# A change to a kernel

A Trainium2 kernel in raw Bass. Each change is traced through the code before it is run; then its result is given, and at the end why.

## The inputs

From the reference program:

~~~python
kernel_name = 'mk_conv_seq_d2_conv_nchw192_r2_380ab9'
~~~

The reference program's inputs, by name, type and shape:

~~~text
x: float32 [8, 96, 32, 32]
L0_conv_W_in: float32 [96, 384]
L0_conv_conv_w: float32 [192, 1, 4]
L0_conv_conv_b: float32 [192]
L0_conv_W_x: float32 [192, 38]
L0_conv_W_dt: float32 [6, 192]
L0_conv_b_dt: float32 [192]
L0_conv_A_log: float32 [192, 16]
L0_conv_D: float32 [192]
L0_conv_W_out: float32 [192, 96]
L0_conv_ln_g: float32 [96]
L0_conv_ln_b: float32 [96]
L1_conv_ln_g: float32 [96]
L1_conv_ln_b: float32 [96]
L1_conv_W_in: float32 [96, 384]
L1_conv_conv_w: float32 [192, 4]
L1_conv_conv_b: float32 [192]
L1_conv_W_xproj: float32 [192, 38]
L1_conv_W_dt: float32 [6, 192]
L1_conv_b_dt: float32 [192]
L1_conv_A_log: float32 [192, 16]
L1_conv_D: float32 [192]
L1_conv_W_out: float32 [192, 96]
~~~

## The kernel

This version passes the check below. Parts that the changes do not touch are left out, as marked.

~~~python
import itertools
import numpy as np
import concourse.bass as bass
from concourse import mybir
from contextlib import ExitStack
B, C, H, W = 8, 96, 32, 32
T = H * W
DI = 2 * C
NS = 16
RANK = C // 16
TAPS = 4
P = 128
DM = DI - P
PAIRS = B // 2
HALF = T // 2
BIG = 1.0e34
EPS = 1e-5
ROWS, FWD, BWD = "rows", "fwd", "bwd"
LAYER = {ROWS: 0, FWD: 1, BWD: 1}
TILES = 3
B_ROWS = 2 * NS
SPLIT_ROWS = B_ROWS + 2 * RANK
C_AT = 64
X_ROWS = C_AT + 2 * NS
DT_TERMS = ((0, 0), (0, 1), (1, 0), (1, 1), (0, 2), (2, 0))
# ... lines 26 to 32 stand in the diff
B_LEAD = 6
BY_POOL = {ROWS: (2, 8, 13, 17, 19, 23, 26, 30, 31, 37, 47),
           FWD: (3, 7, 9, 11, 13, 15, 16, 17, 20, 25, 27, 31, 42),
# ... lines 36 to 46 stand in the diff
for _layer in range(2):
    _cols["w_xr", _layer] = (_at, DI)
    _at += DI
    _cols["taps", _layer] = (_at, TAPS * DI)
    _at += TAPS * DI
for _layer in range(2):
# ... lines 53 to 66 stand in the diff
    for u in range(6):
        out.append((at["xr"][u], "xr_first", u))
        out.append((at["xr"][u] + 1, "xr", u))
        out.append((at["xr"][u] + 2, "silu", u))
# ... lines 71 to 85 stand in the diff
            out.append((at["z"][u] + 1, "gate", u))
    return [(s, name, kind, pair, i) for s, name, i in sorted(out, key=lambda x: x[0])]
def fills_post(kind, pair, at=None):
    t = at or POST[kind]
    out = [(t["gated"][k], "gated", k) for k in range(TILES)]
    out += [(t["w_out"][c], "w_out", c) for c in range(4)]
    if kind == ROWS:
        out += [(t["centre"][c], "centre", c) for c in range(4)]
        out += [(t["var"][c], "var", c) for c in range(8)]
        out += [(t["log"][i], "log", i) for i in range(4)]
        out += [(t["rstd"][i], "rstd", i) for i in range(4)]
        out += [(t["norm"][i], "norm", i) for i in range(4)]
# ... lines 98 to 120 stand in the diff
    def item(kind, pair, *fills):
        slots = [[] for _ in range(STEPS)]
        for f in fills:
            for s, *job in f:
                slots[s].append(tuple(job))
        return {"kind": kind, "pair": pair, "slots": slots}
    def alone(*fills):
# ... lines 128 to 165 stand in the diff
        part["step"] = step
        if part["kind"]:
            step += STEPS
        for slot in part["slots"]:
# ... lines 170 to 176 left out
def build_program(nc, x, wpack, out):
    f32, bf16 = mybir.dt.float32, mybir.dt.bfloat16
    ALU, ACT = mybir.AluOpType, mybir.ActivationFunctionType
    PARTS = plan()
    ITEMS = [p for p in PARTS if p["kind"]]
    ALL_STEPS = STEPS * len(ITEMS)
    with ExitStack() as ctx:
        sb = lambda name, shape, dt=f32: ctx.enter_context(nc.sbuf_tensor(name, shape, dt))
# ... lines 185 to 192 stand in the diff
        w_conv = sb("w_conv", [C, 2, TAPS, DI])
# ... lines 194 to 206 stand in the diff
        b_centre = sb("b_centre", [C, 1])
        w_sum = sb("w_sum", [P, 2])
        ring = sb("ring", [P, RING, T])
        c_ring = sb("c_ring", [P, C_RING, T])
# ... lines 211 to 217 stand in the diff
        b_rows = nc.dram_tensor("b_rows", (2, 2, NS, T), f32, kind="Internal").ap()
        c_rows = nc.dram_tensor("c_rows", (2, 2, NS, T), f32, kind="Internal").ap()
# ... lines 220 to 231 stand in the diff
            return ROWS if pair == PAIRS - 1 else FWD
        yv_of = lambda kind, pair, k: yv[y_name(kind, pair)][:, k, :]
        sz_of = lambda kind, pair, k: sz[y_name(kind, pair)][:, k, :]
# ... lines 235 to 245 stand in the diff
        produced = [sem(f"bank_produced_{i}") for i in range(2)]
        evacuated = [sem(f"bank_evacuated_{i}") for i in range(2)]
        K = {n: {k: sem(f"{n}_{k}") for k in LAYER} for n in (
            "skip_done", "hi_done", "mid_ready", "c_cut", "hi_ready", "bc_loaded", "dt_loaded",
            "dt_exp", "dt_logged", "dt_added", "set_ready")}
        u_done = sem("u_done_rows")
        th_ready = sem("tanh_ready")
        gated_done = {k: sem(f"gated_done_{k}") for k in (ROWS, BWD)}
        x_loaded = [sem(f"x_loaded_{i}") for i in range(2)]
        out_stored, logged, rstd_done, norm_done = sem("out_stored"), sem("logged"), sem("rstd_done"), sem("norm_done")
        affine_done, s_split, s_sums = sem("affine_done"), sem("w_dt_split"), sem("w_sums")
        unit_of = {j[:4]: j[4] for p in PARTS for slot in p["slots"] for j in slot}
        by_pool = [g % STEPS in BY_POOL[ITEMS[g // STEPS]["kind"]] for g in range(ALL_STEPS)]
        pool_steps = [g for g in range(ALL_STEPS) if by_pool[g]]
# ... lines 260 to 274 stand in the diff
        made = {"silu": "xr", "gate": "z"}
        takes = lambda name: "xr_first" if name in ("xr", "silu") else "z" if name == "gate" else name
        def unit_for(name, kind, pair, i):
            return unit_of[takes(name), kind, pair, i]
        def landed(eng, name, kind, pair, *which):
            last = {}
            for i in which:
                u = unit_for(name, kind, pair, i)
# ... lines 283 to 294 stand in the diff
        def step_at(g):
            it = ITEMS[g // STEPS]
            s = g % STEPS
            return it["kind"], it["pair"], s // NS, s % NS
        def walk(order, job, LEAD=LEAD, **phases):
            for n, part in enumerate(PARTS):
                if not part["kind"]:
                    for j in part["slots"][0]:
                        job(*j)
                    continue
                g0 = part["step"]
                if n and not PARTS[n - 1]["kind"]:
                    for phase in order:
                        if phase in LEAD:
                            for g in range(LEAD[phase]):
                                phases[phase](g0 + g)
                for s in range(STEPS):
                    for phase in order:
                        if phase == "jobs":
                            for j in part["slots"][s]:
                                job(*j)
                        elif phase in LEAD:
                            if s + LEAD[phase] < STEPS or PARTS[n + 1]["kind"]:
                                phases[phase](g0 + s + LEAD[phase])
                        else:
                            phases[phase](g0 + s)
        @block.sync
        def _(sp):
# ... lines 323 to 329 left out
            sp.dma_start(ring[0:DT_ROWS, 0:2, 0:3 * P],
                         wpack[0:DT_ROWS, _cols["w_dt", 0][0]:].rearrange("p (l c) -> p l c", l=2)).then_inc(s_w, 16)
            def job(name, kind, pair, i, unit, use):
                if name == "load":
                    dst = source(kind, pair)
                    if pair > 1:
                        if pair > 2:
                            landed(sp, "z", ROWS, pair - 1, 4, 5)
                        wait(sp, out_stored, 64 * (pair - 2))
# ... lines 339 to 399 stand in the diff
                kind, pair, k, n = step_at(g)
                if g % STEPS == 0:
                    pe.wait_ge(K["bc_loaded"][kind], BC_LOADS * (pair + 1))
                if by_pool[g]:
# ... lines 404 to 428 stand in the diff
                room(unit)
                for n, (w, m) in enumerate(terms):
                    last = nc.tensor.matmul(bank[0:rows, unit % 2, :], w, m, start=(n == 0), stop=(n == len(terms) - 1))
                last.then_inc(produced[unit % 2], 1)
            def convolve(unit, kind, pair, k, j, shifts):
                layer, src = LAYER[kind], source(kind, pair)
                if k < 2:
                    parts = [(0, P, k * 0, k)]
                else:
                    parts = [(b * DM, DM, P, b) for b in range(2)]
# ... lines 439 to 457 left out
            def job(name, kind, pair, i, unit, use):
# ... lines 459 to 486 left out
                    nc.tensor.matmul(bank[0:C, unit % 2, 0:1], col("centre")[0:C, :], col("ln")[0:C, 1:2],
                                     start=True, stop=True).then_inc(produced[unit % 2], 1)
# ... lines 489 to 496 left out
                elif name == "w_out":
                    pe.wait_ge(gated_done[kind], 3 * (pair + 1))
                    w, own = col("w_out", layer), slice(k * DM, (k + 1) * DM)
                    product(unit, C, [(w[:, 0:C], half(yv_of(kind, pair, k), j)),
                                      (w[own, C:2 * C], half(yv_of(kind, pair, 2), j)[own, :])])
                elif name == "centre":
                    pe.wait_ge(norm_done, 4 * pair + k + 1)
                    product(unit, C, [(w_centre[:, :], half(x1[:, k, :], j))])
                elif name == "var":
# ... lines 506 to 512 stand in the diff
            for layer in range(2):
# ... lines 514 to 523 stand in the diff
                m = dve_before[g]
                if m >= A_RING:
                    act.wait_ge(h_ready, dve_steps[m - A_RING] + 1)
                decay(g, a_ring[:, a_slot(g), :], a_ready)
            def look_ahead_psum(g):
                if g >= ALL_STEPS or not by_pool[g]:
                    return
                wait(act, h_ready, g - 1)
# ... lines 532 to 540 left out
            def empty(unit, last):
                last.then_inc(evacuated[unit % 2], 1)
            def job(name, kind, pair, i, unit, use):
# ... lines 544 to 546 left out
                if name == "xr":
# ... lines 548 to 554 left out
                    nc.scalar.activation(src, src, ACT.Tanh, bias=bias).then_inc(th_ready, 1)
                elif name == "skip" and kind != BWD:
                    landed(act, "silu", kind, pair, 2 * i, 2 * i + 1)
                    nc.scalar.activation(yv_of(kind, pair, i), xs[:, i, :], ACT.Identity,
                                         scale=sm[:, m_of(i), 6:7]).then_inc(K["skip_done"][kind], 1)
                elif name == "z":
                    src = full(unit)
                    table("exp_and_others")
                    nc.scalar.activation(half(sz_of(kind, pair, k), j), src, ACT.Copy)
# ... lines 564 to 593 stand in the diff
                elif name == "w_out":
                    src = full(unit)[0:C, :]
                    if kind == ROWS:
# ... lines 597 to 600 left out
                elif name == "centre":
                    src = full(unit)[0:C, :]
# ... lines 603 to 623 left out
        def _(dve):
            dve.wait_ge(s_w, 80)
            nc.vector.memset(eps[:, :], EPS)
            for layer in range(2):
                w = small[layer][:, :, 0:5]
                last = nc.vector.tensor_scalar(w, w, 0.5, None, ALU.mult)
            last.then_inc(s_halved, 1)
            def fold(layer):
                w_l = w_conv[:, layer, :, :]
                x_l = a_ring[0:C, 0:1, layer * DI:(layer + 1) * DI].to_broadcast([C, TAPS, DI])
                nc.vector.scalar_tensor_tensor(out=w_l, in0=w_l, scalar=0.5, in1=x_l, op0=ALU.mult, op1=ALU.mult).then_inc(s_taps, 1)
            fold(0)
# ... lines 636 to 647 stand in the diff
                    part = w_dt[:, layer, :, :].rearrange("p k c -> p (k c)")
                    masks = col("split")[0:DT_ROWS, :]
                    nc.vector.tensor_copy(hi, f).then_inc(s_split, 1)
                    dve.wait_ge(s_split, 4 * layer + 1)
                    nc.vector.scalar_tensor_tensor(out=f, in0=hi, scalar=masks[:, 0:1], in1=f, op0=ALU.mult, op1=ALU.add).then_inc(s_split, 1)
                    dve.wait_ge(s_split, 4 * layer + 2)
                    nc.vector.tensor_copy(hi, f).then_inc(s_split, 1)
                    dve.wait_ge(s_split, 4 * layer + 3)
                    nc.vector.scalar_tensor_tensor(out=part, in0=hi, scalar=masks[:, 1:2], in1=f, op0=ALU.mult, op1=ALU.add).then_inc(s_split, 1)
# ... lines 657 to 664 left out
                nc.vector.tensor_scalar(w_centre[:, :], col("centre")[0:C, :], col("ln")[0:C, 0:1], None, ALU.mult)
                dve.wait_ge(s_sums, 3)
                dve.wait_ge(s_nega, 2)
# ... lines 668 to 670 left out
                last = nc.vector.tensor_scalar(neg_a[:, :, :], neg_a[:, :, :], -1.0, None, ALU.mult)
                last.then_inc(s_const, 1)
            def look_ahead(g):
                if g >= ALL_STEPS:
                    return
# ... lines 676 to 685 stand in the diff
                if j == 0:
                    dve.wait_ge(K["skip_done"][kind], 3 * pair + k + 1)
                    if kind == FWD:
# ... lines 689 to 699 stand in the diff
                h = ring[:, g % RING, :]
                if by_pool[g]:
                    dve.wait_ge(a_in_psum, pool_before[g] + 1)
                    dve.wait_ge(b_made, pool_before[g] + 1)
                    a, b = b_ps[:, g % 2, :], b_ring[:, b_slot(g), :]
                else:
# ... lines 706 to 712 stand in the diff
                                             op0=ALU.mult, op1=ALU.add).then_inc(h_ready, 1)
            def take_last(g):
# ... lines 715 to 717 left out
            def job(name, kind, pair, i, unit, use):
# ... lines 719 to 735 left out
                elif name == "skip" and kind == BWD:
                    dve.wait_ge(K["skip_done"][FWD], 3 * pair + i + 1)
                    landed(dve, "silu", kind, pair, 2 * i, 2 * i + 1)
                    y = yv_of(kind, pair, i)
                    nc.vector.scalar_tensor_tensor(out=y, in0=xs[:, i, :], scalar=sm[:, m_of(i), 6:7], in1=y,
                                                   op0=ALU.mult, op1=ALU.add).then_inc(K["skip_done"][kind], 1)
                elif name == "split_hi":
# ... lines 743 to 753 stand in the diff
        @block.gpsimd
        def _(pool):
# ... lines 756 to 774 stand in the diff
                    if kind != ROWS:
                        nc.gpsimd.tensor_tensor(u, d, xs[:, i, :], ALU.mult).then_inc(K["set_ready"][kind], 1)
                        return
                    nc.gpsimd.tensor_tensor(u, d, xs[:, i, :], ALU.mult).then_inc(u_done, 1)
                    pool.wait_ge(u_done, 3 * pair + nth(i))
                    starts = d.rearrange("p (s t) -> p s t", t=W)[:, :, 0:1]
                    nc.gpsimd.memset(starts, BIG).then_inc(K["set_ready"][kind], 1)
                elif name == "gated":
                    pool.wait_ge(y_taken, 2 * (tile_of(kind, pair) + i + 1))
# ... lines 784 to 793 left out
def pack(inputs):
    wp = np.zeros((P, NCOL), np.float32)
    def put(name, layer, a, row=0, at=0):
        c = _cols[name, layer][0] + at
        wp[row:row + a.shape[0], c:c + a.shape[1]] = a
    for layer, pre in enumerate(("L0_conv_", "L1_conv_")):
        g = lambda n: np.asarray(inputs[pre + n])
        w_in, w_x, w_dt, w_out = g("W_in"), g("W_x" if layer == 0 else "W_xproj"), g("W_dt"), g("W_out")
# ... lines 802 to 806 left out
        for b in range(2):
# ... lines 808 to 810 left out
            for q in range(len(DT_TERMS)):
                put("w_dt", layer, w_dt[:, :P], RANK * (2 * q + b), b * P)
                put("w_dt", layer, w_dt[:, P:], RANK * (2 * q + b), 2 * P + b * DM)
        put("w_out", layer, w_out[:P])
# ... lines 815 to 826 stand in the diff
        for g in range(3):
            for n in range(NS):
                sel[(g * 2 + b) * NS + n, b, n] = 1.0
    split = np.zeros((DT_ROWS, 2), np.float32)
    for q, (_, g) in enumerate(DT_TERMS):
# ... lines 832 to 847 left out
~~~

## The check

Each version is built for the chip and then run in the instruction-level simulator with its race detector on. The run must end, and the outputs must be finite and agree with the reference within bounds. A version can fail by a data race, a semaphore race, a deadlock, NaN or inf, wrong values, a read of memory that it has not written, or a refusal by the build. The simulator fills memory that was never written with NaN and refuses most reads of bytes that still belong to an earlier tile. The race detector takes semaphore waits and drains, with what follows from them, as order. Queue order serves between TensorE's matmuls and transposes, except in the row-tile case below; on another engine it does not order a compute instruction's write after an earlier compute instruction's read, whatever the distance. It also counts as data races, when nothing orders them, two engines on one PSUM bank and 32-partition quadrant, reads included; two matmuls from different row tiles of one tiling mode into one bank and quadrant; and two Pool instructions in which different Q7 cores both read or both write the same 16 partitions, the cores being counted from each operand's start partition. A wait on an engine's compute instruction covers its earlier compute instructions. Most reads of SBUF or PSUM bytes last written under another tensor's name are refused, padding included.

## Change 1, to the kernel above

~~~diff
--- before.py
+++ after.py
@@ -26,7 +26,7 @@
 DT_ROWS = 2 * RANK * len(DT_TERMS)
 STEPS = TILES * NS
 RING = 6
-C_RING = 4
+C_RING = 3
 C_LEAD = 3
 A_RING = 2
 B_RING = 2
@@ -36,11 +36,11 @@
            BWD: (5, 7, 10, 11, 15, 16, 19, 21, 23, 27, 31, 33, 41, 43)}
 _cols, _at = {}, 0
 for _name, _n in [("w_z", DI), ("w_dbl", 3 * X_ROWS), ("w_out", 2 * C),
-                  ("small", 2 * 7), ("a_log", 2 * NS)]:
+                  ("small", 2 * 7), ("a_log", 3 * NS // 2)]:
     for _layer in range(2):
         _cols[_name, _layer] = (_at, _n)
         _at += _n
-for _name, _n in [("ident", P), ("mean", C), ("centre", C), ("sel", 2 * NS), ("split", 2), ("ln", 4)]:
+for _name, _n in [("stack", DM), ("mean", C), ("centre", C), ("sel", 2 * NS), ("split", 2), ("ln", 4)]:
     _cols[_name, None] = (_at, _n)
     _at += _n
 NKEPT = _at
@@ -53,14 +53,15 @@
     _cols["w_dt", _layer] = (_at, 3 * P)
     _at += 3 * P
 NCOL = _at
-PE_ORDER = ("ahead", "sum_0", "jobs", "sum_1")
+PE_ORDER = ("ahead", "sum", "jobs")
 ACT_ORDER = ("ahead_a2", "ahead_a", "jobs")
 SP_ORDER = ("ahead_b", "ahead_c", "jobs")
 POOL_ORDER = ("ahead_b", "product", "jobs")
 DVE_ORDER = ("take_0", "scan", "take_1", "ahead", "jobs", "last")
 LEAD = {"ahead": 1, "ahead_c": C_LEAD, "ahead_a": 2, "ahead_a2": 1, "ahead_b": 3}
 SP_LEAD = dict(LEAD, ahead_b=B_LEAD)
-SUM_LAG = 4
+SUM_LAG = 3
+TAKE_AT = 4
 def fills_prep(kind, pair, at=None):
     at = at or PREP
     out = []
@@ -71,15 +72,15 @@
     for k in range(TILES):
         out.append((at["skip"][k], "skip", k))
     for j in range(2):
-        for n, name in enumerate(("dbl", "split_hi", "split_mid", "split_lo")):
+        for n, name in enumerate(("dbl", "split_hi", "split_mid", "split_lo", "bc_in")):
             out.append((at["dbl"][j] + n, name, j))
-    out.append((at["dbl"][1] + 4, "bc_in", 0))
     for u in range(6):
         out.append((at["dt"][u], "dt", u))
     for k in range(TILES):
         out.append((at["exp"][k], "dt_exp", k))
         out.append((at["ln"][k], "dt_ln", k))
         out.append((at["u"][k], "u", k))
+        out.append((at["two"][k], "two", k))
     if kind != BWD:
         for u in range(6):
             out.append((at["z"][u], "z", u))
@@ -98,23 +99,26 @@
         out += [(t["affine"][i], "affine", i) for i in range(2)]
     return [(s, name, kind, pair, i) for s, name, i in sorted(out, key=lambda x: x[0])]
 PREP = dict(xr=(0, 2, 4, 6, 8, 10), skip=(14, 16, 16), dbl=(13, 16),
-            dt=(22, 23, 34, 34, 27, 26), exp=(26, 38, 31), ln=(30, 39, 33), u=(31, 42, 34),
-            z=(18, 20, 22, 24, 25, 28))
-POST = {ROWS: dict(gated=(2, 2, 7), w_out=(12, 13, 15, 17), var=(19, 20, 20, 21, 33, 34, 35, 35),
-                   log=(30, 30, 38, 39), rstd=(31, 31, 42, 44), norm=(31, 31, 43, 44), centre=(33, 33, 33, 34),
-                   affine=(44, 46)),
-        BWD: dict(gated=(0, 2, 4), w_out=(11, 12, 13, 14))}
-LATER = {"skip": (0, 1, 2), "dt": {4: 1, 5: 2, 2: 6, 3: 7},
-         "dt_exp": {2: 3, 1: 9}, "dt_ln": {2: 3, 1: 9}, "u": {2: 4, 1: 10}}
-LATER_Z = (8, 9, 10, 24, 30, 32)
-SECOND_ROWS = dict(xr=(12, 14, 16, 18, 20, 22), skip=(26, 28, 30),
-                   dbl=(25, 28), dt=(34, 35, 38, 39, 36, 37), exp=(36, 40, 38), ln=(37, 42, 39),
-                   u=(38, 43, 39), z=(36, 37, 39, 40, 41, 43))
-FAST_POST = dict(gated=(1, 2, 4), w_out=(6, 7, 9, 9), var=(7, 9, 9, 9, 17, 18, 20, 21), log=(9, 11, 20, 21),
-                 rstd=(11, 13, 22, 22), norm=(11, 13, 22, 24), centre=(14, 14, 16, 16), affine=(23, 26))
-FIRST_IMAGE = dict(xr=(28, 29, 31, 32, 34, 35), skip=(42, 43, 45),
-                   dbl=(38, 41), dt=(47, 48, 50, 52, 48, 49), exp=(49, 52, 51), ln=(51, 56, 51),
-                   u=(61, 63, 62), z=(1, 3, 5, 7, 9, 11))
+            dt=(22, 23, 34, 35, 50, 51), exp=(24, 36, 52), ln=(25, 37, 53), u=(26, 39, 55), two=(32, 48, 64),
+            z=(18, 20, 25, 26, 28, 30))
+POST = {ROWS: dict(gated=(2, 2, 8), w_out=(12, 13, 15, 17), var=(19, 20, 20, 21, 36, 37, 37, 38),
+                   log=(30, 30, 40, 40), rstd=(31, 31, 43, 44), norm=(31, 31, 43, 44), centre=(33, 33, 34, 34),
+                   affine=(45, 46)),
+        BWD: dict(gated=(0, 2, 8), w_out=(11, 12, 13, 14))}
+FIRST = dict(xr=(0, 1, 2, 3, 4, 5), skip=(48, 49, 50), dbl=(12, 13),
+             dt=(22, 23, 48, 48, 51, 52), exp=(24, 49, 53), ln=(25, 49, 53), u=(26, 50, 55), two=(27, 51, 64),
+             z=(56, 57, 58, 72, 78, 80))
+SECOND_ROWS = dict(xr=(12, 14, 16, 18, 20, 22), skip=(26, 28, 30), dbl=(25, 28),
+                   dt=(34, 35, 38, 39, 50, 51), exp=(36, 40, 52), ln=(37, 42, 53), u=(38, 43, 55), two=(39, 48, 64),
+                   z=(36, 37, 39, 40, 41, 43))
+FAST_POST = dict(gated=(1, 2, 8), w_out=(9, 10, 11, 12), var=(12, 12, 13, 13, 18, 18, 20, 21), log=(13, 14, 20, 21),
+                 rstd=(14, 15, 22, 22), norm=(14, 15, 22, 24), centre=(15, 15, 16, 17), affine=(23, 26))
+FIRST_IMAGE = dict(xr=(28, 29, 31, 32, 34, 35), skip=(42, 43, 45), dbl=(38, 41),
+                   dt=(47, 48.1, 97, 98, 101, 102), exp=(48.2, 99, 103), ln=(48.3, 99, 103), u=(48.4, 100, 104),
+                   two=(48.5, 101, 112), z=(99, 103, 104, 105, 107, 109))
+FIRST_BACK = dict(PREP, xr=(0, 2, 4, 6, 10, 12), skip=(16, 17, 18), dbl=(15, 18),
+                  dt=(23, 24, 34, 35, 50, 51), exp=(25, 36, 52), ln=(26, 37, 53), u=(27, 39, 55))
+SECOND_POST = dict(POST[ROWS], w_out=(14, 15, 17, 19), var=(21, 22, 23, 23, 36, 37, 37, 38))
 CONSTANTS = 18.5
 BANKED = {"constants", "xr_first", "z", "dbl", "dt", "w_out", "centre", "var"}
 def plan():
@@ -128,38 +132,37 @@
         jobs = sorted((x for f in fills for x in f), key=lambda x: x[0])
         return {"kind": None, "slots": [[tuple(x[1:]) for x in jobs]]}
     load = lambda pair, slot: [(slot, "load", ROWS, pair, 0)]
-    z_jobs = lambda fills, them: [x for x in fills if (x[1] in ("z", "gate")) == them]
-    now, later = load(0, -2) + load(1, -1) + [(CONSTANTS, "constants", ROWS, 0, 0)], []
-    first = dict(PREP, xr=(0, 1, 2, 3, 4, 5), dbl=(12, 13), z=LATER_Z)
-    for s, name, kind, pair, i in fills_prep(ROWS, 0, first):
-        if name in ("z", "gate"):
-            later.append((s, name, kind, pair, i))
-        elif name == "skip" or name in LATER and i in LATER[name]:
-            later.append((LATER[name][i], name, kind, pair, i))
-        else:
-            now.append((s, name, kind, pair, i))
-    later.sort(key=lambda x: x[0])
+    def cut(fills, lo, hi):
+        return [(x[0] - lo, *x[1:]) for x in fills if lo <= x[0] < hi]
+    spill = lambda fills, lo=STEPS: cut(fills, lo, lo + STEPS)
+    own = lambda fills: cut(fills, 0, STEPS)
+    first = load(0, -2) + load(1, -1) + [(CONSTANTS, "constants", ROWS, 0, 0)] + fills_prep(ROWS, 0, FIRST)
     second = fills_prep(ROWS, 1, SECOND_ROWS)
-    image = z_jobs(fills_prep(FWD, 0, FIRST_IMAGE), False)
-    first_z = z_jobs(fills_prep(FWD, 0, FIRST_IMAGE), True)
+    image = fills_prep(FWD, 0, FIRST_IMAGE)
     parts = [
-        alone(now),
-        item(ROWS, 0, later, second),
-        item(ROWS, 1, fills_post(ROWS, 0, FAST_POST), [x for x in image if x[0] < STEPS]),
-        alone([x for x in image if x[0] >= STEPS]),
+        alone(cut(first, -2, STEPS)),
+        item(ROWS, 0, spill(first), own(second)),
+        item(ROWS, 1, spill(second), fills_post(ROWS, 0, FAST_POST), own(image)),
+        alone(cut(image, STEPS, 2 * STEPS)),
     ]
+    late = spill(image, 2 * STEPS)
     for p in range(1, PAIRS):
         if p > 1:
-            parts.append(item(ROWS, p, fills_post(BWD, p - 2), fills_prep(FWD, p - 1)))
-        fills = [fills_post(ROWS, p), fills_prep(BWD, p - 1)]
-        if p == 1:
-            fills.insert(0, first_z)
+            prep = fills_prep(FWD, p - 1)
+            parts.append(item(ROWS, p, late, fills_post(BWD, p - 2), own(prep)))
+            late = spill(prep)
+        prep = fills_prep(BWD, p - 1, FIRST_BACK if p == 1 else None)
+        fills = [late, fills_post(ROWS, p, SECOND_POST if p == 1 else None), own(prep)]
+        late = spill(prep)
         if p + 1 < PAIRS:
             fills.append(load(p + 1, 20))
         parts.append(item(FWD, p - 1, *fills))
-        parts.append(item(BWD, p - 1, fills_prep(ROWS, p + 1) if p + 1 < PAIRS else fills_prep(FWD, p)))
-    parts.append(item(FWD, PAIRS - 1, fills_post(BWD, PAIRS - 2), fills_prep(BWD, PAIRS - 1)))
-    parts.append(item(BWD, PAIRS - 1))
+        prep = fills_prep(ROWS, p + 1) if p + 1 < PAIRS else fills_prep(FWD, p)
+        parts.append(item(BWD, p - 1, late, own(prep)))
+        late = spill(prep)
+    prep = fills_prep(BWD, PAIRS - 1)
+    parts.append(item(FWD, PAIRS - 1, late, fills_post(BWD, PAIRS - 2), own(prep)))
+    parts.append(item(BWD, PAIRS - 1, spill(prep)))
     parts.append(alone(fills_post(BWD, PAIRS - 1)))
     step = unit = use = 0
     for part in parts:
@@ -185,8 +188,7 @@
         ps = lambda name, shape: ctx.enter_context(nc.psum_tensor(name, shape, f32))
         sem = lambda name: ctx.enter_context(nc.semaphore(name))
         wp = sb("wp", [P, NKEPT])
-        sel = sb("sel", [C, 2, NS], bf16)
-        sel_m = sb("sel_m", [C, NS, 2, P // 2], bf16)
+        sel = sb("sel", [C, 2, NS, DM], bf16)
         io = sb("io", [C, 2, T])
         x1 = sb("x1", [C, 2, T])
         scratch = sb("scratch", [C, 2, T])
@@ -194,13 +196,13 @@
         xs = sb("xs", [P, TILES, T])
         yv = {k: sb(f"yv_{k}", [P, TILES, T]) for k in (ROWS, FWD)}
         sz = {k: sb(f"sz_{k}", [P, TILES, T]) for k in (ROWS, FWD)}
-        delta_ab = sb("delta_ab", [P, 2, T])
-        u_ab = sb("u_ab", [P, 2, T])
-        delta_m = sb("delta_m", [P, 2, T])
-        u_m = sb("u_m", [P, 2, T])
+        delta_in = sb("delta_in", [P, T])
+        u_in = sb("u_in", [P, T])
+        delta = sb("delta", [P, 2, 2, T])
+        u_two = sb("u_two", [P, 2, 2, T])
         b_in = sb("b_in", [C, 2, T], bf16)
-        x_out = sb("x_out", [X_ROWS, 2, HALF])
-        parts3 = sb("parts3", [SPLIT_ROWS, 2, 3, HALF], bf16)
+        x_out = sb("x_out", [X_ROWS, HALF])
+        parts3 = sb("parts3", [SPLIT_ROWS, 3, HALF], bf16)
         dt_in = sb("dt_in", [DT_ROWS, T], bf16)
         w_dt = sb("w_dt_parts", [DT_ROWS, 2, 3, P], bf16)
         w_centre = sb("w_centre", [C, C])
@@ -211,7 +213,7 @@
         a_ring = sb("a_ring", [P, A_RING, T])
         b_ring = sb("b_ring", [P, B_RING, T])
         eps = sb("eps", [C, 1])
-        neg_a = sb("neg_a", [P, 2, 2 * NS])
+        neg_a = sb("neg_a", [P, 2, 3 * NS // 2])
         b_ps = ps("b_ps", [P, 2, T])
         y_ps = ps("y_ps", [P, T])
         bank = ps("bank", [P, 2, HALF])
@@ -220,12 +222,16 @@
         def col(name, layer=None):
             at, n = _cols[name, layer]
             return wp[:, at:at + n]
-        ident = col("ident")
+        stack = col("stack")
         small = [col("small", l).rearrange("p (m c) -> p m c", m=2) for l in range(2)]
         ordinal = {(it["kind"], it["pair"]): n for n, it in enumerate(ITEMS)}
         parity = lambda kind, pair: ordinal[kind, pair] % 2
-        delta_of = lambda kind, pair, k: delta_ab[:, k, :] if k < 2 else delta_m[:, parity(kind, pair), :]
-        u_of = lambda kind, pair, k: u_ab[:, k, :] if k < 2 else u_m[:, parity(kind, pair), :]
+        phase_of = lambda kind, pair, k: TILES * ordinal[kind, pair] + k
+        def two(buffer, g):
+            return buffer[:, g // NS % 2, g % 2, :]
+        def batch_and_block(g):
+            k, sub = g % STEPS // NS, g % 2
+            return (k, sub) if k < 2 else (sub, 2)
         def y_name(kind, pair):
             if kind == ROWS:
                 return FWD if pair == 0 else ROWS
@@ -235,11 +241,12 @@
         half = lambda ap, j: ap[:, j * HALF:(j + 1) * HALF]
         m_of = lambda k: 0 if k < 2 else 1
         squares = lambda b: scratch[:, b, :]
-        s_sel, s_w, s_const, s_nega = sem("sel_made"), sem("weights_in"), sem("constants_ready"), sem("a_made")
+        s_w, s_const, s_nega = sem("weights_in"), sem("constants_ready"), sem("a_made")
         s_halved, s_taps, taps_in = sem("small_halved"), sem("taps_folded"), sem("taps_in")
         b_ready, b_used, b_made = sem("b_ready"), sem("b_used"), sem("b_made")
         b_spread = [sem(f"b_spread_{i}") for i in range(B_RING)]
         a_in_psum = sem("a_in_psum")
+        two_loaded = [sem(f"two_loaded_{i}") for i in range(2)]
         c_spread, c_kept = [sem(f"c_spread_{i}") for i in range(C_RING)], sem("c_kept")
         a_ready, h_ready = sem("a_ready"), sem("h_ready")
         g_ready, g_summed, y_taken = sem("g_ready"), sem("g_summed"), sem("y_taken")
@@ -260,15 +267,16 @@
         dve_steps = [g for g in range(ALL_STEPS) if not by_pool[g]]
         pool_before = list(itertools.accumulate([0] + [int(x) for x in by_pool]))
         dve_before = [g - n for g, n in enumerate(pool_before)]
-        dmas = lambda g: 2 if g % STEPS // NS == 2 else 1
-        c_uses, spread = [], [0] * C_RING
+        c_load, c_last = [], []
         for g in range(ALL_STEPS):
-            spread[g % C_RING] += dmas(g)
-            c_uses.append(16 * spread[g % C_RING])
-        b_uses, spread = {}, [0] * B_RING
-        for m, g in enumerate(pool_steps):
-            spread[m % B_RING] += dmas(g)
-            b_uses[g] = 16 * spread[m % B_RING]
+            if g % 2 and g % STEPS // NS < 2:
+                c_last[-1] = g
+            else:
+                c_last.append(g)
+            c_load.append(len(c_last) - 1)
+        c_uses = lambda g: 32 * (c_load[g] // C_RING + 1)
+        c_slot = lambda g: c_load[g] % C_RING
+        b_uses = lambda g: 32 * (pool_before[g] // B_RING + 1)
         b_slot = lambda g: pool_before[g] % B_RING
         a_slot = lambda g: dve_before[g] % A_RING
         use_of = {j[:4]: j[5] for p in PARTS for slot in p["slots"] for j in slot}
@@ -283,12 +291,14 @@
                 last[u % 2] = max(last.get(u % 2, 0), u // 2 + 1)
             for b in sorted(last):
                 eng.wait_ge(evacuated[b], last[b])
-        ready_order = {k: sorted(range(TILES), key=lambda t: (PREP["u"][t], t)) for k in LAYER}
-        nth = lambda k: ready_order[ROWS].index(k) + 1
+        nth = lambda k: k + 1
         def source(kind, pair):
             return x1 if kind != ROWS or pair == 1 else io
-        BC_LOADS, DT_LOADS = 16 * 3, 16 * len(DT_TERMS)
+        BC_LOADS, DT_LOADS, TWO_LOADS = 32 * 3, 32 * len(DT_TERMS), 16 * 8
         block = ctx.enter_context(nc.Block())
+        def wait_two(eng, g):
+            q = g // NS
+            eng.wait_ge(two_loaded[q % 2], TWO_LOADS * (q // 2 + 1))
         def wait(eng, s, value):
             if value > 0:
                 eng.wait_ge(s, value)
@@ -339,61 +349,68 @@
                     for b in range(2):
                         sp.dma_start(dst[:, b, :], x[2 * pair + b]).then_inc(x_loaded[pair % 2], 16)
                 elif name == "bc_in":
-                    slot = parity(kind, pair)
-                    sp.wait_ge(K["c_cut"][kind], 2 * (pair + 1))
-                    wait(sp, g_ready, STEPS * (ordinal[kind, pair] - 1))
-                    for h in range(2):
-                        sp.dma_start(half(b_rows[slot].rearrange("b n t -> (b n) t"), h),
-                                     x_out[0:B_ROWS, h, :]).then_inc(c_kept, 16)
-                        sp.dma_start(half(c_rows[slot].rearrange("b n t -> (b n) t"), h),
-                                     x_out[C_AT:X_ROWS, h, :]).then_inc(c_kept, 16)
-                    landed(sp, "dbl", kind, pair, 0, 1)
-                    both = lambda dst: dst.rearrange("p (j t) -> p j t", j=2)
+                    slot, n = parity(kind, pair), ordinal[kind, pair]
+                    sp.wait_ge(K["c_cut"][kind], 2 * pair + i + 1)
+                    wait(sp, g_ready, STEPS * (n - 1))
+                    sp.dma_start(half(b_rows[slot].rearrange("b n t -> (b n) t"), i), x_out[0:B_ROWS, :]).then_inc(c_kept, 16)
+                    sp.dma_start(half(c_rows[slot].rearrange("b n t -> (b n) t"), i), x_out[C_AT:X_ROWS, :]).then_inc(c_kept, 16)
+                    if n:
+                        landed(sp, "dt", ITEMS[n - 1]["kind"], ITEMS[n - 1]["pair"], 4, 5)
+                    landed(sp, "dbl", kind, pair, i)
+                    for g in range(3):
+                        sp.dma_start(half(b_in[B_ROWS * g:B_ROWS * (g + 1), slot, :], i),
+                                     parts3[0:B_ROWS, g, :]).then_inc(K["bc_loaded"][kind], 16)
                     for q, (g, _) in enumerate(DT_TERMS):
-                        sp.dma_start(both(dt_in[2 * RANK * q:2 * RANK * (q + 1), :]),
-                                     parts3[B_ROWS:SPLIT_ROWS, :, g, :]).then_inc(K["dt_loaded"][kind], 16)
-                    for g in range(3):
-                        sp.dma_start(both(b_in[B_ROWS * g:B_ROWS * (g + 1), slot, :]),
-                                     parts3[0:B_ROWS, :, g, :]).then_inc(K["bc_loaded"][kind], 16)
+                        sp.dma_start(half(dt_in[2 * RANK * q:2 * RANK * (q + 1), :], i),
+                                     parts3[B_ROWS:SPLIT_ROWS, g, :]).then_inc(K["dt_loaded"][kind], 16)
+                elif name == "two":
+                    q = phase_of(kind, pair, i)
+                    wait(sp, h_ready, NS * (q - 1))
+                    sp.wait_ge(K["set_ready"][kind], 3 * pair + nth(i))
+                    for src, dst in ((delta_in, delta), (u_in, u_two)):
+                        for sub in range(2):
+                            for e in range(2):
+                                sp.dma_start(dst[e * DM:(e + 1) * DM, q % 2, sub, :],
+                                             src[sub * DM:(sub + 1) * DM, :]).then_inc(two_loaded[q % 2], 16)
                 elif name == "w_out" and kind == BWD:
                     b, j = i // 2, i % 2
                     landed(sp, name, kind, pair, i)
                     sp.dma_start(half(out[2 * pair + b], j), half(io[:, b, :], j)).then_inc(out_stored, 16)
-            def spread_row(dst, rows, k, n, landed_in):
-                if k < 2:
-                    sp.dma_start(dst, rows[k, n:n + 1, :].to_broadcast([P, T])).then_inc(landed_in, 16)
-                    return
-                for b in range(2):
-                    sp.dma_start(dst[b * DM:(b + 1) * DM, :],
-                                 rows[b, n:n + 1, :].to_broadcast([DM, T])).then_inc(landed_in, 16)
+            def spread_rows(dst, rows, g, landed_in):
+                batch, m = batch_and_block(g)[0], g % NS // 2
+                for e in range(2):
+                    sp.dma_start(dst[e * DM:(e + 1) * DM, :],
+                                 rows[batch, 2 * m + e:2 * m + e + 1, :].to_broadcast([DM, T])).then_inc(landed_in, 16)
             def look_ahead_c(g):
                 if g >= ALL_STEPS:
                     return
-                kind, pair, k, n = step_at(g)
+                kind, pair = step_at(g)[0:2]
                 if g % STEPS == 0:
                     sp.wait_ge(c_kept, 64 * (g // STEPS + 1))
-                wait(sp, g_ready, g - C_RING + 1)
-                spread_row(c_ring[:, g % C_RING, :], c_rows[parity(kind, pair)], k, n, c_spread[g % C_RING])
+                if g and c_load[g] == c_load[g - 1]:
+                    return
+                if c_load[g] >= C_RING:
+                    sp.wait_ge(g_ready, c_last[c_load[g] - C_RING] + 1)
+                spread_rows(c_ring[:, c_slot(g), :], c_rows[parity(kind, pair)], g, c_spread[c_slot(g)])
             def look_ahead_b(g):
                 if g >= ALL_STEPS:
                     return
-                kind, pair, k, n = step_at(g)
+                kind, pair = step_at(g)[0:2]
                 if g % STEPS == 0:
                     sp.wait_ge(c_kept, 64 * (g // STEPS + 1))
                 if by_pool[g]:
                     m = pool_before[g]
                     if m >= B_RING:
                         sp.wait_ge(h_ready, pool_steps[m - B_RING] + 1)
-                    spread_row(b_ring[:, b_slot(g), :], b_rows[parity(kind, pair)], k, n, b_spread[b_slot(g)])
+                    spread_rows(b_ring[:, b_slot(g), :], b_rows[parity(kind, pair)], g, b_spread[b_slot(g)])
             walk(SP_ORDER, job, SP_LEAD, ahead_b=look_ahead_b, ahead_c=look_ahead_c)
             sp.wait_ge(out_stored, 64 * PAIRS)
         @block.tensor
         def _(pe):
             pe.wait_ge(s_w, 80)
-            def pick(k, n):
-                if k < 2:
-                    return sel[:, k, n:n + 1].to_broadcast([C, P])
-                return sel_m[:, n, :, :].rearrange("p b c -> p (b c)")
+            def pick(g):
+                m = g % NS // 2
+                return sel[:, batch_and_block(g)[0], 2 * m:2 * m + 2, :].rearrange("p e c -> p (e c)")
             def look_ahead(g):
                 if g >= ALL_STEPS:
                     return
@@ -404,25 +421,25 @@
                     return
                 wait(pe, h_ready, g - 1)
                 for j in range(2):
-                    last = nc.tensor.matmul(half(b_ps[:, g % 2, :], j), pick(k, n), half(b_in[:, parity(kind, pair), :], j), start=True, stop=True)
+                    last = nc.tensor.matmul(half(b_ps[:, g % 2, :], j), pick(g), half(b_in[:, parity(kind, pair), :], j), start=True, stop=True)
                 last.then_inc(b_ready, 1)
-            def sum_half(g, j):
-                n = g % NS
-                pe.wait_ge(g_ready, g + 1)
+            def sum_half(pair_of, j):
+                n = 2 * pair_of % NS
+                pe.wait_ge(g_ready, 2 * pair_of + 2)
                 if n == 0:
-                    wait(pe, y_taken, 2 * (g // NS - 1) + j + 1)
-                nc.tensor.matmul(half(y_ps[:, :], j), ident, half(ring[:, g % RING, :], j),
-                                 start=(n == 0), stop=(n == NS - 1)).then_inc(g_summed, 1)
-            def sum_0(g):
-                if g >= SUM_LAG:
-                    sum_half(g - SUM_LAG, 0)
-            def sum_1(g):
-                if g >= SUM_LAG:
-                    sum_half(g - SUM_LAG, 1)
-                if g == ALL_STEPS - 1:
-                    for left in range(g - SUM_LAG + 1, g + 1):
-                        for j in range(2):
-                            sum_half(left, j)
+                    wait(pe, y_taken, 2 * (2 * pair_of // NS - 1) + j + 1)
+                for sub in range(2):
+                    last = nc.tensor.matmul(half(y_ps[sub * DM:(sub + 1) * DM, :], j), stack,
+                                            half(ring[:, (2 * pair_of + sub) % RING, :], j),
+                                            start=(n == 0), stop=(n == NS - 2))
+                last.then_inc(g_summed, 1)
+            def sum_at(s):
+                t = s - SUM_LAG
+                if t > 0:
+                    sum_half((t - 1) // 2, 0 if t % 2 else 1)
+                if s == ALL_STEPS - 1:
+                    for t in range(s - SUM_LAG + 1, ALL_STEPS + 1):
+                        sum_half((t - 1) // 2, 0 if t % 2 else 1)
             def room(unit):
                 wait(pe, evacuated[unit % 2], unit // 2)
             def product(unit, rows, terms):
@@ -506,7 +523,7 @@
                     c = i % 4
                     landed(pe, "w_out" if i < 4 else "centre", kind, pair, c)
                     product(unit, C, [(col("mean")[0:C, :], half(squares(c // 2), c % 2))])
-            walk(PE_ORDER, job, ahead=look_ahead, sum_0=sum_0, sum_1=sum_1)
+            walk(PE_ORDER, job, ahead=look_ahead, sum=sum_at)
         @block.scalar
         def _(act):
             act.wait_ge(s_w, 80)
@@ -514,10 +531,10 @@
                 nc.scalar.activation(neg_a[:, layer, :], col("a_log", layer), ACT.Exp).then_inc(s_nega, 1)
             act.wait_ge(s_halved, 1)
             def decay(g, dst, done):
-                kind, pair, k, n = step_at(g)
-                act.wait_ge(K["set_ready"][kind], 3 * pair + nth(k))
-                nc.scalar.activation(dst, delta_of(kind, pair, k), ACT.Exp,
-                                     scale=neg_a[:, LAYER[kind], m_of(k) * NS + n:m_of(k) * NS + n + 1]).then_inc(done, 1)
+                at = batch_and_block(g)[1] * NS // 2 + g % NS // 2
+                wait_two(act, g)
+                nc.scalar.activation(dst, two(delta, g), ACT.Exp,
+                                     scale=neg_a[:, LAYER[step_at(g)[0]], at:at + 1]).then_inc(done, 1)
             def look_ahead(g):
                 if g >= ALL_STEPS or by_pool[g]:
                     return
@@ -564,30 +581,38 @@
                     nc.scalar.activation(src, src, ACT.Tanh, scale=0.5).then_inc(th_ready, 1)
                 elif name == "dbl":
                     src = full(unit)
-                    nc.scalar.activation(x_out[:, i, :], src[0:X_ROWS, :], ACT.Copy).then_inc(K["c_cut"][kind], 1)
-                    nc.scalar.activation(parts3[:, i, 0, :], src[0:SPLIT_ROWS, :], ACT.Copy).then_inc(K["hi_ready"][kind], 1)
+                    n = ordinal[kind, pair]
+                    wait(act, c_kept, 32 * (2 * n + i))
+                    nc.scalar.activation(x_out[:, :], src[0:X_ROWS, :], ACT.Copy).then_inc(K["c_cut"][kind], 1)
+                    if i == 1:
+                        act.wait_ge(K["bc_loaded"][kind], BC_LOADS * pair + BC_LOADS // 2)
+                        act.wait_ge(K["dt_loaded"][kind], DT_LOADS * pair + DT_LOADS // 2)
+                    elif n:
+                        before = ITEMS[n - 1]
+                        act.wait_ge(K["bc_loaded"][before["kind"]], BC_LOADS * (before["pair"] + 1))
+                        act.wait_ge(K["dt_loaded"][before["kind"]], DT_LOADS * (before["pair"] + 1))
+                    nc.scalar.activation(parts3[:, 0, :], src[0:SPLIT_ROWS, :], ACT.Copy).then_inc(K["hi_ready"][kind], 1)
                 elif name == "constants":
                     empty(unit, nc.scalar.activation(b_centre[:, :], full(unit)[0:C, 0:1], ACT.Copy))
                     act.wait_ge(s_const, 1)
                 elif name == "split_mid":
                     act.wait_ge(K["hi_done"][kind], 2 * pair + i + 1)
                     u = unit_for("dbl", kind, pair, i)
-                    nc.scalar.activation(parts3[:, i, 1, :], bank[0:SPLIT_ROWS, u % 2, :], ACT.Copy).then_inc(K["mid_ready"][kind], 1)
+                    nc.scalar.activation(parts3[:, 1, :], bank[0:SPLIT_ROWS, u % 2, :], ACT.Copy).then_inc(K["mid_ready"][kind], 1)
                 elif name == "dt":
                     src = full(unit)
-                    if k < 2 and ordinal[kind, pair]:
-                        upto = STEPS * (ordinal[kind, pair] - 1) + NS * (k + 1)
-                        act.wait_ge(b_used, dve_before[upto])
-                        wait(act, b_made, pool_before[upto])
+                    q = phase_of(kind, pair, k)
+                    if q and j == 0:
+                        wait_two(act, NS * (q - 1))
                     bias = sm[:, m_of(k), 5:6]
-                    nc.scalar.activation(half(u_of(kind, pair, k), j), src, ACT.Relu, bias=bias)
-                    empty(unit, nc.scalar.activation(half(delta_of(kind, pair, k), j), src, ACT.Abs, bias=bias))
+                    nc.scalar.activation(half(u_in[:, :], j), src, ACT.Relu, bias=bias)
+                    empty(unit, nc.scalar.activation(half(delta_in[:, :], j), src, ACT.Abs, bias=bias))
                 elif name == "dt_exp":
-                    d = delta_of(kind, pair, i)
+                    d = delta_in[:, :]
                     landed(act, "dt", kind, pair, 2 * i, 2 * i + 1)
                     nc.scalar.activation(d, d, ACT.Exp, scale=-1.0).then_inc(K["dt_exp"][kind], 1)
                 elif name == "dt_ln":
-                    d = delta_of(kind, pair, i)
+                    d = delta_in[:, :]
                     table("natural_log_exp_and_others")
                     act.wait_ge(K["dt_exp"][kind], 3 * pair + nth(i))
                     nc.scalar.activation(d, d, ACT.Ln, bias=1.0).then_inc(K["dt_logged"][kind], 1)
@@ -636,12 +661,9 @@
             dve.wait_ge(taps_in, 16)
             fold(1)
             def constants():
-                nc.vector.tensor_copy(sel[:, :, :], col("sel")[0:C, :].rearrange("p (b n) -> p b n", b=2)).then_inc(s_sel, 1)
-                dve.wait_ge(s_sel, 1)
+                picks = col("sel")[0:C, :].rearrange("p (b n o) -> p b n o", b=2, o=1)
                 for b in range(2):
-                    last = nc.vector.tensor_copy(sel_m[:, :, b, :],
-                                                 sel[:, b, :].rearrange("p (n o) -> p n o", o=1).to_broadcast([C, NS, P // 2]))
-                last.then_inc(s_sel, 1)
+                    nc.vector.tensor_copy(sel[:, b, :, :], picks[:, b, :, :].to_broadcast([C, NS, DM]))
                 for layer in range(2):
                     f = ring[0:DT_ROWS, layer, 0:3 * P]
                     hi = ring[0:DT_ROWS, 2 + layer, 0:3 * P // 2].bitcast(bf16)
@@ -676,10 +698,10 @@
                 kind, pair, k, n = step_at(g)
                 if by_pool[g]:
                     return
-                dve.wait_ge(K["set_ready"][kind], 3 * pair + nth(k))
+                wait_two(dve, g)
                 dve.wait_ge(b_ready, dve_before[g] + 1)
                 b = b_ps[:, g % 2, :]
-                nc.vector.tensor_tensor(b, u_of(kind, pair, k), b, ALU.mult).then_inc(b_used, 1)
+                nc.vector.tensor_tensor(b, two(u_two, g), b, ALU.mult).then_inc(b_used, 1)
             def take(tile, j):
                 it = ITEMS[tile // TILES]
                 kind, pair, k = it["kind"], it["pair"], tile % TILES
@@ -689,11 +711,11 @@
                         dve.wait_ge(K["skip_done"][BWD], 3 * pair + k + 1)
                     if kind == BWD:
                         dve.wait_ge(y_taken, 2 * (tile - TILES + 1))
-                dve.wait_ge(g_summed, 2 * NS * (tile + 1) - 1 + j)
+                dve.wait_ge(g_summed, NS * (tile + 1) - 1 + j)
                 y = half(yv_of(kind, pair, k), j)
                 nc.vector.tensor_tensor(y, y, half(y_ps[:, :], j), ALU.add).then_inc(y_taken, 1)
             def take_at(g, j):
-                if g % NS == SUM_LAG and g >= NS:
+                if g % NS == TAKE_AT and g >= NS:
                     take(g // NS - 1, j)
             def scan(g):
                 kind, pair, k, n = step_at(g)
@@ -706,7 +728,7 @@
                     dve.wait_ge(a_ready, dve_before[g] + 1)
                     dve.wait_ge(b_used, dve_before[g] + 1)
                     a, b = a_ring[:, a_slot(g), :], b_ps[:, g % 2, :]
-                wait(dve, g_summed, 2 * (g - RING + 1))
+                wait(dve, g_summed, 2 * ((g - RING) // 2 + 1))
                 if kind == BWD:
                     a, b, h = a[:, ::-1], b[:, ::-1], h[:, ::-1]
                 nc.vector.tensor_tensor_scan(out=h, data0=a, data1=b, initial=0.0,
@@ -743,11 +765,11 @@
                     u = unit_for("dbl", kind, pair, i)
                     dve.wait_ge(K["hi_ready"][kind], 2 * pair + i + 1)
                     v = bank[0:SPLIT_ROWS, u % 2, :]
-                    nc.vector.tensor_tensor(v, v, parts3[:, i, 0, :], ALU.subtract).then_inc(K["hi_done"][kind], 1)
+                    nc.vector.tensor_tensor(v, v, parts3[:, 0, :], ALU.subtract).then_inc(K["hi_done"][kind], 1)
                 elif name == "split_lo":
                     u = unit_for("dbl", kind, pair, i)
                     dve.wait_ge(K["mid_ready"][kind], 2 * pair + i + 1)
-                    nc.vector.tensor_tensor(parts3[:, i, 2, :], bank[0:SPLIT_ROWS, u % 2, :], parts3[:, i, 1, :],
+                    nc.vector.tensor_tensor(parts3[:, 2, :], bank[0:SPLIT_ROWS, u % 2, :], parts3[:, 1, :],
                                             ALU.subtract).then_inc(evacuated[u % 2], 1)
             walk(DVE_ORDER, job, ahead=look_ahead, take_0=lambda g: take_at(g, 0), take_1=lambda g: take_at(g, 1),
                  scan=scan, last=take_last)
@@ -756,19 +778,18 @@
             def look_ahead(g):
                 if g >= ALL_STEPS or not by_pool[g]:
                     return
-                kind, pair, k, n = step_at(g)
-                pool.wait_ge(K["set_ready"][kind], 3 * pair + nth(k))
-                pool.wait_ge(b_spread[b_slot(g)], b_uses[g])
+                wait_two(pool, g)
+                pool.wait_ge(b_spread[b_slot(g)], b_uses(g))
                 b = b_ring[:, b_slot(g), :]
-                nc.gpsimd.tensor_tensor(b, u_of(kind, pair, k), b, ALU.mult).then_inc(b_made, 1)
+                nc.gpsimd.tensor_tensor(b, two(u_two, g), b, ALU.mult).then_inc(b_made, 1)
             def product(g):
                 pool.wait_ge(h_ready, g + 1)
-                pool.wait_ge(c_spread[g % C_RING], c_uses[g])
+                pool.wait_ge(c_spread[c_slot(g)], c_uses(g))
                 r = ring[:, g % RING, :]
-                nc.gpsimd.tensor_tensor(r, r, c_ring[:, g % C_RING, :], ALU.mult).then_inc(g_ready, 1)
+                nc.gpsimd.tensor_tensor(r, r, c_ring[:, c_slot(g), :], ALU.mult).then_inc(g_ready, 1)
             def job(name, kind, pair, i, unit, use):
                 if name == "u":
-                    d, u = delta_of(kind, pair, i), u_of(kind, pair, i)
+                    d, u = delta_in[:, :], u_in[:, :]
                     pool.wait_ge(K["dt_logged"][kind], 3 * pair + nth(i))
                     nc.gpsimd.tensor_tensor(d, d, u, ALU.add).then_inc(K["dt_added"][kind], 1)
                     pool.wait_ge(K["dt_added"][kind], 3 * pair + nth(i))
@@ -815,12 +836,14 @@
         for b in range(2):
             put("w_out", layer, w_out[P:], b * DM, C)
         rows = np.concatenate([g("conv_w").reshape(DI, TAPS), g("conv_b")[:, None], g("b_dt")[:, None], g("D")[:, None]], axis=1)
-        for name, a in (("small", rows), ("a_log", g("A_log"))):
-            put(name, layer, a[:P])
-            put(name, layer, a[P:], 0, a.shape[1])
-            put(name, layer, a[P:], DM, a.shape[1])
+        put("small", layer, rows[:P])
+        put("small", layer, rows[P:], 0, rows.shape[1])
+        put("small", layer, rows[P:], DM, rows.shape[1])
+        for block in range(3):
+            for e in range(2):
+                put("a_log", layer, g("A_log")[block * DM:(block + 1) * DM, e::2], e * DM, block * NS // 2)
         put("ln", None, np.stack([g("ln_g"), g("ln_b")], axis=1), 0, 2 * layer)
-    put("ident", None, np.eye(P, dtype=np.float32))
+    put("stack", None, np.concatenate([np.eye(DM, dtype=np.float32)] * 2))
     put("mean", None, np.full((C, C), 1.0 / C, np.float32))
     sel = np.zeros((C, 2, NS), np.float32)
     for b in range(2):
~~~

### Trace

1. Hunks in order.
- `C_RING` 4 to 3; `a_log` narrows to 24 columns per layer; `ident` becomes `stack` (64 columns).
- Walk orders: the PE gets one `sum` phase; `SUM_LAG` 3, `TAKE_AT` 4.
- `fills_prep`: `bc_in` now once per half j, at `dbl[j] + 4`; new job `two`.
- Slot tables: new `PREP`, `POST`, `FIRST` (`dbl=(12, 13)`), `FIRST_IMAGE`, `FIRST_BACK`; `plan()` spills late jobs into the next item.
- Buffers: `sel` grows, `sel_m` goes; `delta_in`, `u_in` single, `delta`, `u_two` double; `x_out` and `parts3` lose their half index.
- Semaphores: `two_loaded` added, `s_sel` removed; `c_load`/`c_last`/`c_uses` recounted.
- SP: `bc_in` per half, `two`, `spread_rows`. PE: `pick`, pairwise sums into `y_ps`.
- ACT: `decay` from `delta`; `dbl` waits for `c_kept`, `bc_loaded`, `dt_loaded`; `dt` waits for `two_loaded`.
- DVE and Pool: waits and operands follow. `pack`: `a_log` and `stack` layouts.

2. Sum counts. With `t = s - 3`, t=1 is pair 0 half 0 and t=2 is pair 0 half 1. A tile has 8 pairs, so 16 increments, and `NS * (tile + 1) - 1 + j` asks 15 for half 0 and 16 for half 1 of tile 0. Scan 6 waits for `2 * ((6 - 6) // 2 + 1)` = 2, pair 0 complete, which covers ring slots 0 and 1. Scan 7 also asks 2. The tile's last half is summed at PE step 19, and the take is at DVE step 20. The counts agree.

3. Does the `start` of the second `sub` matmul destroy the first one's result? The outputs are partitions 0-63 and 64-127 of one bank. The Trainium skill's PSUM page says that the clear covers only the written quadrants, so they are independent. Both use K=128, so no two row tiles meet. `stack` is [128, 64], adding partition c and c+64, which hold even and odd states. The layout agrees with `a_log`'s `e::2`.

4. C loads. In k<2, steps 2m and 2m+1 share one load, and in k=2 each step has its own. Each load makes two DMAs, 32 increments. Load 3 goes to slot 0 and waits for `g_ready` past the last user of load 0. A slot's second load therefore cannot be in flight beside its first. The counter is sound.

5. `two`. Phase q writes half q%2 after `h_ready` reaches 16(q-1), so all of phase q-2 has been scanned, and each scan has waited for its decay and its B product. `TWO_LOADS` = 128 = 8 DMAs of 16. `dt` of phase q waits for the copies of phase q-1 before overwriting `delta_in`. The order is closed.

6. Now the single-half `x_out` and `parts3`, in the first prologue. `alone(cut(first, -2, STEPS))` sorts jobs by slot, and every engine takes its jobs from that list in order. With `FIRST` `dbl=(12, 13)` the names fall as follows: `dbl 0` 12, `split_hi 0` and `dbl 1` 13, `split_mid 0` and `split_hi 1` 14, `split_lo 0` and `split_mid 1` 15, `bc_in 0` and `split_lo 1` 16, `bc_in 1` 17. ACT's own order is `dbl 0`, `dbl 1`, `split_mid 0`, `split_mid 1`.

7. ACT in `dbl 0`: n=0, `wait(act, c_kept, 0)` is skipped; `x_out` and `parts3[:, 0, :]` are written. In `dbl 1`: `wait(act, c_kept, 32 * (2 * n + i))` asks 32. SP's `bc_in 0` needs `c_cut` 1, which is there, and its two stores give 32. That wait opens.

8. `dbl 1` next executes `act.wait_ge(K["bc_loaded"][kind], BC_LOADS * pair + BC_LOADS // 2)`, which is 48, with BC_LOADS = 96. Who supplies 48? Only the three `b_in` DMAs in `bc_in 0`, three times 16. Ahead of them in `bc_in 0` stands `landed(sp, "dbl", kind, pair, i)`, which waits for `evacuated` of `dbl 0`'s unit.

9. Who increments that? `split_lo 0` on DVE, `.then_inc(evacuated[u % 2], 1)`, after `dve.wait_ge(K["mid_ready"][kind], 2 * pair + i + 1)` = 1. `mid_ready` is incremented only by ACT's `split_mid 0`. That job is at slot 14, behind `dbl 1` at slot 13 in ACT's stream.

10. Could another increment of `evacuated` open `landed`? The bank's next unit is held by `room`, which waits for this same evacuation, and the count demanded, `u // 2 + 1`, includes this unit. No. Could `dbl 1` pass without waiting? `i == 1` holds and the wait is unconditional. The cycle is closed: ACT `dbl 1` waits for SP `bc_in 0`, that for DVE `split_lo 0`, that for ACT `split_mid 0`, which stands behind `dbl 1`.

11. Does the same occur in other places? With `PREP` `dbl=(13, 16)`, `split_mid 0` is at 15, before `dbl 1` at 16, so this cycle is absent. But `bc_in 0` is at SP slot 17, after that slot's look-aheads. In a BWD item, `look_ahead_b(23)` waits for `pool_steps[m - 2] + 1`; the list has 19, 21, 23, so it needs scan 19. Step 19 is a Pool step, whose decay ACT issues at slot 17 or later (leads are at most 2), while ACT stands at slot 16 in `dbl 1` waiting for `c_kept`. That is a second cycle, later in the program.

12. In ROWS items the entries are 17, 19, 23, so only scan 17 is needed, which ACT has already fed; FWD has no 23. `FIRST_IMAGE` (38, 41): at SP slot 42 `ahead_c(45)` waits for product 42, and decay 43 has been issued at ACT slot 41, so it passes.

13. `silu`'s waits before overwriting `xs`, now that `u` 2 falls in the next item, are in left-out lines, so that place stays open. It lies after the prologue and does not affect the finding.

14. Ranking. The prologue cycle of steps 6 to 10 is certain on every schedule, since it consists of in-order streams and fixed counts, and it comes before the first scan. The BWD cycle would follow if the first were absent. No earlier race or unwritten read shows in the traced lines. The forecast is that the run stops with ACT in `dbl 1` of the first image pair.

Verdict before the run: it deadlocks (chance of passing: 3 in 100).

### Result

The version deadlocked.

~~~text
DeadlockException: Deadlock detected!
simulate(): machine quiescent with 24 timeline(s) still parked — deadlock:
  core 0 I-14078: parked on SemWait { wait: SyncWait { sync_type: semaphore, id: 151, ant_name: Some("dt_logged_rows"), wait_mode: sem_ge_imm, wait_value: Some(1), wait_reg: None }, receive_overhead_ns: 35 }
  core 0 I-2499: parked on SemWait { wait: SyncWait { sync_type: semaphore, id: 125, ant_name: Some("bank_evacuated_0"), wait_mode: sem_ge_imm, wait_value: Some(4), wait_reg: None }, receive_overhead_ns: 29 }
  core 0 I-66: parked on SemWait { wait: SyncWait { sync_type: semaphore, id: 125, ant_name: Some("bank_evacuated_0"), wait_mode: sem_ge_imm, wait_value: Some(4), wait_reg: None }, receive_overhead_ns: 0 }
  core 0 I-6763: parked on SemWait { wait: SyncWait { sync_type: semaphore, id: 142, ant_name: Some("bc_loaded_rows"), wait_mode: sem_ge_imm, wait_value: Some(48), wait_reg: None }, receive_overhead_ns: 4 }
  core 0 I-9908: parked on SemWait { wait: SyncWait { sync_type: semaphore, id: 139, ant_name: Some("hi_ready_rows"), wait_mode: sem_ge_imm, wait_value: Some(2), wait_reg: None }, receive_overhead_ns: 7 }
[cut]
~~~

## Trying a fix

Steps 6 to 10 found it: I-6763 waits for `bc_loaded_rows` 48, two timelines for `bank_evacuated_0` 4. `FIRST` must put `dbl 1` behind `split_mid 0`. Step 11's BWD cycle needs `ahead_b(23)` behind `bc_in 0`, so the B lead must be 5.

~~~diff
--- before.py
+++ after.py
@@ -31,5 +31,5 @@
 A_RING = 2
 B_RING = 2
-B_LEAD = 6
+B_LEAD = 5
 BY_POOL = {ROWS: (2, 8, 13, 17, 19, 23, 26, 30, 31, 37, 47),
            FWD: (3, 7, 9, 11, 13, 15, 16, 17, 20, 25, 27, 31, 42),
@@ -106,5 +106,5 @@
                    affine=(45, 46)),
         BWD: dict(gated=(0, 2, 8), w_out=(11, 12, 13, 14))}
-FIRST = dict(xr=(0, 1, 2, 3, 4, 5), skip=(48, 49, 50), dbl=(12, 13),
+FIRST = dict(xr=(0, 1, 2, 3, 4, 5), skip=(48, 49, 50), dbl=(12, 15),
              dt=(22, 23, 48, 48, 51, 52), exp=(24, 49, 53), ln=(25, 49, 53), u=(26, 50, 55), two=(27, 51, 64),
              z=(56, 57, 58, 72, 78, 80))
~~~

ACT now takes `split_mid 0` at 14 and `dbl 1` at 15, so `bc_in 0` can supply 48 and 96; `bc_in 1` at 19 still precedes `dt 0` at 22. In BWD items SP reaches `bc_in 0` at slot 17 after `ahead_b(22)`, and B rows still lead Pool's look-ahead by two slots. No buffer or unit order changes. The left-out waits of `silu`, and races that the deadlock hid, are the main risk. Chance of passing: 62 in 100.

The patched version passed the check.

The run confirms that the patched version ends with correct values; it was not run on a chip. `dbl=(12, 15)` cures the prologue cycle by reordering alone. `B_LEAD = 5` removes step 11's cycle by reading the code, but no run tested it alone, so its need rests on that reading. It gives up one slot of B prefetch lead in every item; by the code, 5 is not the only choice: moving `bc_in 0` one slot earlier in the BWD item's prep also puts it before `ahead_b(23)` (not run).

## Why change 1 failed

The deciding rule comes from the code: each engine executes its waits in program order, so a wait can never be met when a job that must supply it stands behind it in the same stream. DVE closes a second cycle in the same prologue, since `split_hi 1` stands ahead of `split_lo 0` and needs `dbl 1`. Before the change `x_out` and `parts3` had a slot per half, so `dbl 1` had no such wait.

The Trainium skill's page on debugging hangs lists unsatisfiable semaphore waits as a cause of hangs, so a chip would hang too (not run).

The trace in hindsight. The forecast was right, and steps 6 to 10 decided it. The "only" in step 9 is too strong: `split_mid 1` raises `mid_ready` too, though it also stands behind `dbl 1` on ACT, so the conclusion holds. The "Only" in step 8 is too strong in the same way: the `b_in` DMAs of `bc_in 1` raise `bc_loaded` too, but they stand behind `bc_in 0` on SP. Step 9 is also incomplete: DVE parks at `split_hi 1`, ahead of `split_lo 0`. Step 11's later cycle in the BWD item follows from the code, but the failing run stopped before it and the patched version has no such order: SP issues `ahead_b(23)` at slot 18, after `bc_in 0` at 17. Step 13 left the waits of `silu` open; they are still not shown, but the patched version, which keeps them, passed the check.

To carry over. When a buffer loses its per-half slot and the second producer must wait for the first half's copies, list each engine's jobs in order and check that no job that those copies need stands behind the new wait, or, on any engine, behind a job that depends on that wait.
